# A change to a kernel

A Trainium2 kernel in raw Bass. Each change is traced through the code before it is run; then its result is given, and at the end why.

## The inputs

The reference program's inputs, by name, type and shape:

~~~text
r_dense_t: float32 [2048, 256]
ids: int32 [2048, 26]
tbl_0: float32 [12500, 64]
tbl_1: float32 [1250, 64]
tbl_2: float32 [125000, 64]
tbl_3: float32 [1000, 64]
tbl_4: float32 [1000, 64]
tbl_5: float32 [12500, 64]
tbl_6: float32 [1000, 64]
tbl_7: float32 [1250, 64]
tbl_8: float32 [12500, 64]
tbl_9: float32 [125000, 64]
tbl_10: float32 [1250, 64]
tbl_11: float32 [12500, 64]
tbl_12: float32 [1250, 64]
tbl_13: float32 [12500, 64]
tbl_14: float32 [1250, 64]
tbl_15: float32 [1250, 64]
tbl_16: float32 [1250, 64]
tbl_17: float32 [125000, 64]
tbl_18: float32 [1000, 64]
tbl_19: float32 [12500, 64]
tbl_20: float32 [1000, 64]
tbl_21: float32 [1000, 64]
tbl_22: float32 [12500, 64]
tbl_23: float32 [1250, 64]
tbl_24: float32 [12500, 64]
tbl_25: float32 [1250, 64]
W_top1: float32 [768, 512]
b_top1: float32 [512]
W_top2: float32 [512, 256]
b_top2: float32 [256]
W_top3: float32 [256, 1]
L0_rec_Wd: float32 [128, 256]
L0_rec_gd: float32 [128]
L0_rec_bd: float32 [128]
L0_rec_Ws: float32 [128, 64]
L0_rec_gs: float32 [128]
L0_rec_bs: float32 [128]
L0_rec_Wsi: float32 [32, 26]
L0_rec_gsi: float32 [32]
L0_rec_bsi: float32 [32]
L0_rec_Wl: float32 [512, 528]
L0_rec_gl: float32 [512]
L0_rec_bl: float32 [512]
~~~

## The kernel

This version passes the check below. Parts that the changes do not touch are left out, as marked.

~~~python
from contextlib import ExitStack
import numpy as np
import concourse.bass as bass
from concourse import mybir
F32 = mybir.dt.float32
F32R = mybir.dt.float32r
I32 = mybir.dt.int32
ALU = mybir.AluOpType
ACT = mybir.ActivationFunctionType
AX = mybir.AxisListType
P = 128
NF = 26
DS = 64
E = 128
PJ = 32
DD = 256
KOUT = 512
KUSE = 384
H1, H2 = 512, 256
EPS = 1e-5
BATCH = 2048
SUPERS = 4
ITERS = 4
SUPER = BATCH // SUPERS
GROUP = 64
TILES = GROUP * NF // P
CHUNKS = [(0, 4), (4, 7), (7, 10), (10, 13)]
STEPS = ITERS * len(CHUNKS)
BS = GROUP // 4
QC = PJ + 2
TW = 4 * PJ + 8
NG = PJ // 4
OFF = [sum(4 * (4 * h + 3) for h in range(g)) for g in range(NG + 1)]
XOFF, ROFF, SXOFF, ONEOFF = OFF[NG], OFF[NG] + PJ, OFF[NG] + 2 * PJ, OFF[NG] + 2 * PJ + 1
FCH = 5
FEAT = FCH * P
WINDOW = 6
BM = ONEOFF - 4 * P + 1
VECS, VN = {}, 0
for _name, _n in (("gs", 1), ("gd", 1), ("bd", 1), ("gr", 1), ("ga", FCH), ("gb", FCH), ("ba", FCH), ("bb", FCH),
                  ("gl", 3), ("bl", 3), ("b1", 4), ("b2", 2), ("w3", 2), ("rowmask", 4)):
    VECS[_name] = (VN, _n)
    VN += _n
def first_sample(i):
    return P * i // NF
def last_sample(i):
    return (P * i + P - 1) // NF
def u_pieces(k):
    out = []
    for i in range(TILES):
        a, b = max(first_sample(i), BS * k), min(last_sample(i) + 1, BS * (k + 1))
        if a < b:
            out.append((i, a, b))
    return out
def parts(name, last, each, slots):
    total, out, at = last * each, [], 0
    for i in range(len(slots)):
        end = total * (i + 1) // len(slots)
        items = []
        while at < end:
            k = at // each
            stop = min(end, (k + 1) * each)
            items.append((name, k, at - k * each, stop - k * each))
            at = stop
        out.append((slots[i], items))
    return out
SLOTS = [[] for _ in range(2 * STEPS)]
for _at, _items in ([(0, [("dense_turn", 0), ("dense_turn", 1)]), (1, [("dense_product", 0)]),
                     (2, [("x_sums", 0)]), (3, [("x_spread", 0)]),
                     (4, [("turn_gram", 0), ("turn_gram", 1)]), (5, [("turn_gram", 2), ("turn_gram", 3)]),
                     (6, [("turn_gram", 4), ("turn_gram", 5)]), (7, [("turn_gram", 6)]),
                     (8, [("turn_gram", 7), ("turn_gram", 8)]), (9, [("turn_gram", 9)]),
                     (10, [("turn_feat", 0), ("turn_feat", 1)]),
                     (11, [("turn_feat", 2), ("turn_feat", 3)]), (12, [("turn_feat", 4)])]
                    + parts("linear", 4, 15, range(13, 19))
                    + [(19, [("turn_dense", 0)]), (20, [("turn_dense", 1), ("turn_z", 0)]),
                       (21, [("turn_z", 1), ("turn_z", 2)])]
                    + parts("layer1", 4, 15, range(22, 28)) + parts("layer2", 2, 12, range(28, 31))
                    + [(31, [("layer3", 0), ("sum_x", 0)])]):
    SLOTS[_at] += _items
OF_THIS_SUPER = ("sum_x", "dense_turn", "dense_product", "x_sums", "x_spread", "move_early")
EARLY = 3
PRODUCTS = {"linear": 15, "layer1": 15, "layer2": 12}
def readers(late):
    slots = [[] for _ in range(2 * STEPS)]
    for at, items in enumerate(SLOTS):
        for name, k, *cut in items:
            for part, (stage, by) in late.items():
                if stage == name and (not cut or cut[1] == PRODUCTS[name]):
                    slots[at + by].append((part, k))
    return slots
def run_slot(stage, slots, at, s, b):
    for name, *args in slots[at]:
        if name == "sum_x" and b is None:
            continue
        of = s if name in OF_THIS_SUPER else b
        if of is not None:
            stage[name](of, *args)
def after(s, n, k=1):
    return not isinstance(s, int) or STEPS * s + n >= k
def back_to(s, n):
    if n >= 0:
        return (s, n) if not isinstance(s, int) or s < SUPERS else None
    if isinstance(s, int) and s == 0:
        return None
    return (s - 1, n + STEPS)
def build(nc, a, out):
    ctx = ExitStack()
    with ctx:
        def sb(name, shape, dt=F32):
            return ctx.enter_context(nc.sbuf_tensor(name, shape, dt))
        def psum(name, shape):
            return ctx.enter_context(nc.psum_tensor(name, shape, F32))
        def sem(name):
            return ctx.enter_context(nc.semaphore(name))
# ... lines 116 to 119 left out
        ps_b = [psum(f"ps_b{i}", [P, 512]) for i in range(2)]
        big = sb("big", [P, 3 * P + TILES * WINDOW])
        ident, center, blockmask = big[:, 0:P], big[:, P:2 * P], big[:, 2 * P:3 * P]
        window = big[:, 3 * P:].rearrange("p (i w) -> p i w", w=WINDOW)
        small = sb("small", [PJ, PJ + NF])
# ... lines 125 to 128 left out
        def vec(name):
            at, n = VECS[name]
            return vecs[:, at:at + n]
# ... lines 132 to 149 left out
        b1z = sb("b1z", [P, 4])
# ... lines 151 to 163 left out
        gram_all, gram_early = sb("gram_all", [P, PJ + 8, P]), sb("gram_early", [P, PJ + 8, 2, 4 * EARLY])
        dense = sb("dense", [P, 4, DD])
        d_hi, d_lo = sb("d_hi", [P, 2, 512], F32R), sb("d_lo", [P, 2, 512], F32R)
        xa, xb = sb("xa", [P, 512]), sb("xb", [P, 512])
        std_x, rstd_x = sb("std_x", [P, 4]), sb("rstd_x", [P, 4])
        xt = sb("xt", [P, 4, P])
        feat = sb("feat", [P, 4, FEAT])
        f_hi, f_lo = sb("f_hi", [P, FCH, 512], F32R), sb("f_lo", [P, FCH, 512], F32R)
        stats, mv = sb("stats", [P, 4, 6]), sb("mv", [P, 4, 2])
        std_o, rstd_o = sb("std_o", [P, 4]), sb("rstd_o", [P, 4])
        zn = sb("zn", [P, 4, KUSE])
        z_hi, z_lo = sb("z_hi", [P, 3, 512], F32R), sb("z_lo", [P, 3, 512], F32R)
        yrow = sb("yrow", [1, 512])
        shift_t = prod[:].rearrange("p w d -> p (w d)").rearrange("p (k e) -> p k e", k=4)
        w_raw = feat[:].rearrange("p j f -> p (j f)").rearrange("p (c m) -> p c m", c=5)
        zn_flat = zn[:].rearrange("p j k -> p (j k)")
        w2_raw = zn_flat[:, 0:4 * H2].rearrange("p (c m) -> p c m", c=4)
        bmat = zn_flat[:, 4 * H2:4 * H2 + FCH * BM].rearrange("p (c m) -> p c m", c=FCH)
        spread = scaled[0:NF].rearrange("p i g d -> p i (g d)")
        h1_hi, h1_lo = f_hi[:, 0:4, :], f_lo[:, 0:4, :]
        h2 = zn_flat[:, 0:2 * 512].rearrange("p (m b) -> p m b", m=2)
        h1f = [feat[:, m, 0:512] for m in range(4)]
        s_ids, s_dense, s_out = sem("ids_loaded"), sem("dense_loaded"), sem("out_stored")
        s_const, s_vecs, s_wl, s_w1, s_w2 = (sem("front_weights_loaded"), sem("vectors_loaded"), sem("wl_loaded"),
# ... lines 188 to 190 left out
        s_row = [[sem(f"rows_landed_{b}_{i}") for i in range(TILES)] for b in range(2)]
        pp, dp, pw, dw, s_chain = (sem("prep_pe"), sem("prep_dve"), sem("back_weights_pe"), sem("back_weights_dve"),
                                   sem("prep_chain"))
        s_tr, s_t, s_u, s_y, s_z = sem("embt_done"), sem("t_done"), sem("u_done"), sem("y_done"), sem("gram_done")
        s_dt, s_xp, s_xv, s_xs = sem("dense_turned"), sem("x_product"), sem("x_variance"), sem("rstd_x_spread")
        s_q, s_sx, s_ft, s_o = sem("gram_turned"), sem("sum_x_done"), sem("feat_turned"), sem("block_out")
        s_zt, s_et, s_h1, s_h2, s_yo = (sem("z_turned"), sem("dense_turned_again"), sem("h1_product"),
                                        sem("h2_product"), sem("y_product"))
        s_yfree = sem("y_row_free")
        a_tr, a_std, a_hi, a_sq, a_sdy, a_z = (sem("embt_copied"), sem("std_s_ready"), sem("u_high"), sem("y_squared"),
                                               sem("std_y_ready"), sem("gram_copied"))
        a_dh, a_xs, a_xd = sem("dense_high"), sem("x_squared"), sem("std_x_ready")
        a_f, a_fh, a_sdo, a_zn, a_zh, a_eh = (sem("feat_by_act"), sem("feat_high"), sem("std_o_ready"), sem("z_ready"),
                                              sem("z_high"), sem("dense_high_again"))
        a_h1, a_h2, a_yo = sem("h1_ready"), sem("h2_ready"), sem("y_row_ready")
        d_prod, d_var, d_rs, d_sc, d_lo_u = (sem("t_times_s"), sem("var_s_ready"), sem("rstd_s_ready"),
                                             sem("rows_scaled"), sem("u_low"))
        d_vy, d_ry, d_t, d_x = sem("var_y_ready"), sem("rstd_y_ready"), sem("tvec_ready"), sem("x_in_tvec")
        d_dl, d_xr, d_xr2, d_dg, d_xn, d_xt = (sem("dense_low"), sem("rstd_x_ready"), sem("rstd_x_copied"), sem("rstd_x_on_diagonal"),
                                        sem("x_normed"), sem("xt_ready"))
        d_early = sem("early_moved")
        d_f, d_fl, d_bn, d_ag, d_ro, d_zl, d_el = (sem("feat_by_dve"), sem("feat_low"), sem("stats_ready"),
                                                   sem("mean_var_ready"), sem("rstd_o_ready"), sem("z_low"),
                                                   sem("dense_low_again"))
        d_h1h, d_h1l = sem("h1_high"), sem("h1_low")
        block = ctx.enter_context(nc.Block())
        def own_block(b, j):
            return b[:, 256 * (j % 2):256 * (j % 2 + 1)].rearrange("t (c j p) -> t c j p", c=2, j=4)[:, :, j, :]
        def gram_place(n, g):
            it, k = divmod(n, 4)
            return 32 * it + 16 * g + 4 * k
        @block.sync
        def _(sp):
            sp.dma_start(ids[:], a["ids"]).then_inc(s_ids, 16)
            sp.dma_start(base[:], a["c_base"]).then_inc(s_ids, 16)
            sp.dma_start(big[:], a["c_big"]).then_inc(s_const, 16)
            sp.dma_start(wsd[:], a["Wsd"]).then_inc(s_const, 16)
# ... lines 228 to 231 left out
            def load_dense(s):
                sp.dma_start(dense[:], a["dense"][bass.ds(s * P, P), :, :]).then_inc(s_dense, 16)
            def store(b):
                sp.wait_ge(a_yo, b + 2)
                sp.dma_start(out[bass.ds(b, 1), :], yrow[0:1, :]).then_inc(s_out, 16)
                sp.wait_ge(s_out, 16 * b + 16)
                sp.sem_inc(s_yfree, 1)
# ... lines 239 to 281 left out
        def _(pe):
            def triple(dst, stationary, moving, first, last):
                (sh, sl), (mh, ml) = stationary, moving
                pe.matmul(dst, sh, mh, start=first, stop=False)
                pe.matmul(dst, sh, ml, start=False, stop=False)
                return pe.matmul(dst, sl, mh, start=False, stop=last)
# ... lines 288 to 300 left out
            def shift_rows():
                pe.wait_ge(dw, 1)
                for c in range(FCH):
                    mm = pe.matmul(ps_b[0][0:BM, :], bmat[:, c, :], w_raw[:, c, :], start=(c == 0), stop=(c == FCH - 1))
                mm.then_inc(pw, 1)
            def shift_layer1():
                pe.wait_ge(s_w1, 16)
                for m in range(4):
                    for c in range(3):
                        mm = pe.matmul(ps_b[1][:, m:m + 1], w_raw[:, c, m * P:(m + 1) * P], bl[:, c:c + 1],
                                       start=(c == 0), stop=(c == 2))
                mm.then_inc(pw, 1)
            def turn_rows(s, n):
                it, c = divmod(n, 4)
                i0, i1 = CHUNKS[c]
                if after(s, n):
                    pe.wait_ge(d_prod, s * STEPS + n)
                for i in range(i0, i1):
                    pe.wait_ge(s_row[it % 2][i], 64 * s + 32 * (it // 2 + 1))
                    mm = pe.transpose(ps_t[:, (i - i0) * P:(i - i0 + 1) * P],
                                      emb[it % 2][:, i, :, :].rearrange("p g d -> p (g d)"), ident)
                mm.then_inc(s_tr, 1)
            def times_gram(s, n):
                i0, i1 = CHUNKS[n % 4]
                pe.wait_ge(a_tr, s * STEPS + n + 1)
                for i in range(i1 - i0):
                    mm = pe.matmul(ps_t[:, i * P:(i + 1) * P], embt[:, i * P:(i + 1) * P], gram2[:],
                                   start=True, stop=True)
                mm.then_inc(s_t, 1)
# ... lines 330 to 343 left out
            def project(s, n, g):
                pe.wait_ge(a_hi, s * 2 * STEPS + 2 * n + g + 1)
                pe.wait_ge(d_lo_u, s * 2 * STEPS + 2 * n + g + 1)
                if after(s, n):
                    pe.wait_ge(d_t, s * 2 * STEPS + 2 * n + g - 1)
                pe.matmul(ps_y[g][:, :], wg_hi[:], upair[:, g, :], start=True, stop=False)
                pe.matmul(ps_y[g][:, :], wg_lo[:], ushift[:, g, :], start=False, stop=True).then_inc(s_y, 1)
            def gram_y(s, n, g):
                pe.wait_ge(d_x, s * STEPS + n + 1)
                pe.wait_ge(d_t, s * 2 * STEPS + 2 * n + g + 1)
                if after(s, n + g):
                    pe.wait_ge(a_z, s * 2 * STEPS + 2 * n + g)
                for t in range(4):
                    tv = tvec[:, n % 2, g, t, :]
                    mm = pe.matmul(ps_z[:, t // 2, (t % 2) * TW:(t % 2 + 1) * TW], tv[:, 0:4 * PJ], tv,
                                   start=True, stop=True)
                mm.then_inc(s_z, 1)
            def dense_turn(s, c):
                if c == 0:
                    pe.wait_ge(s_dense, 16 if isinstance(s, int) else 32 * s)
                if c == 0 and not isinstance(s, int):
                    pe.wait_ge(d_f, 6 * (s - 1) + 1)
                if c == 1 and not isinstance(s, int):
                    pe.wait_ge(a_yo, s)
                for j in range(4):
                    mm = pe.transpose(ps_b[1 - c][:, j * P:(j + 1) * P], dense[:, j, c * P:(c + 1) * P], ident)
                mm.then_inc(s_dt, 1)
            def dense_product(s, _):
                pe.wait_ge(d_dl, 2 * s + 2)
                for c in range(2):
                    mm = triple(ps_b[1][:, :], (wd_hi[:, c, :], wd_lo[:, c, :]), (d_hi[:, c, :], d_lo[:, c, :]),
                                c == 0, c == 1)
                mm.then_inc(s_xp, 1)
            def x_sums(s, _):
                pe.wait_ge(a_xs, s + 1)
                for j in range(4):
                    mm = pe.matmul(ps_b[0][:, j:j + 1], xa[:, j * P:(j + 1) * P], ones[:, 0:1], start=True, stop=True)
                mm.then_inc(s_xv, 1)
            def x_spread(s, _):
                pe.wait_ge(d_dg, s + 1)
                pe.matmul(ps_b[0][:, :], ones[:], xa[:], start=True, stop=True).then_inc(s_xs, 1)
            def sum_x(b, _):
                if not isinstance(b, int):
                    pe.wait_ge(a_h2, 2 * b)
                for j in range(4):
                    mm = pe.matmul(ps_b[1][:, j:j + 1], xt[:, j, :], ones[:, 0:1], start=True, stop=True)
                mm.then_inc(s_sx, 1)
            def turn_gram(b, q):
                if q == 0:
                    pe.wait_ge(a_z, 2 * STEPS * (b + 1))
                    pe.wait_ge(d_early, b + 1)
                    if isinstance(b, int):
                        pe.wait_ge(a_yo, b + 1)
                    else:
                        pe.wait_ge(d_xt, b + 2)
                elif q % 2:
                    pe.wait_ge(d_f, 6 * b + (q - 1) // 2 + 1)
                else:
                    pe.wait_ge(a_f, 5 * b + q // 2)
                for m in range(4):
                    mm = pe.transpose(ps_b[q % 2][:, m * P:(m + 1) * P], gram_all[:, 4 * q + m, :], ident)
                mm.then_inc(s_q, 1)
            def turn_feat(b, c):
                if c == 0:
                    pe.wait_ge(a_f, 5 * b + 5)
                    pe.wait_ge(d_f, 6 * b + 6)
                if c >= 2:
                    pe.wait_ge(d_fl, FCH * b + c - 1)
                for j in range(4):
                    mm = pe.transpose(ps_b[c % 2][:, j * P:(j + 1) * P], feat[:, j, c * P:(c + 1) * P], ident)
                mm.then_inc(s_ft, 1)
            def products(dst, count, first, last, operands, done):
                for at in range(first, last):
                    c, i = divmod(at, 3)
                    mm = pe.matmul(dst, *operands(c, i), start=(at == 0), stop=(at == count - 1))
                if last == count:
                    mm.then_inc(done, 1)
            def linear(b, j, first, last):
                if first == 0:
                    pe.wait_ge(d_fl, FCH * b + FCH)
                    if j >= 2:
                        pe.wait_ge(a_zn, 4 * b + j - 1)
                r = slice(j * P, (j + 1) * P)
                products(ps_b[1 - j % 2][:, :], 15, first, last,
                         lambda c, i: ((f_hi, f_hi, f_lo)[i][:, c, r], (wl_hi, wl_lo, wl_hi)[i][:, c, :]), s_o)
            def turn_dense(b, c):
                if c == 0:
                    pe.wait_ge(s_dense, 32 * b + 48 if not isinstance(b, int) else 32 * SUPERS)
                pe.wait_ge(a_zn, 4 * b + 3 + c)
                for j in range(4):
                    mm = pe.transpose(ps_b[1 - c][:, j * P:(j + 1) * P], dense[:, j, c * P:(c + 1) * P], ident)
                mm.then_inc(s_et, 1)
            def turn_z(b, c):
                if c < 2:
                    pe.wait_ge(d_el, 2 * b + c + 1)
                else:
                    pe.wait_ge(d_zl, 3 * b + 1)
                if c == 0:
                    pe.wait_ge(a_zn, 4 * b + 4)
                for j in range(4):
                    mm = pe.transpose(ps_b[1 - c % 2][:, j * P:(j + 1) * P], zn[:, j, c * P:(c + 1) * P], ident)
                mm.then_inc(s_zt, 1)
            def layer1(b, m, first, last):
                if first == 0:
                    if m == 0:
                        pe.wait_ge(d_zl, 3 * b + 2)
                    elif m == 1:
                        pe.wait_ge(d_zl, 3 * b + 3)
                    else:
                        pe.wait_ge(a_h1, 4 * b + m - 1)
                if first < 12 <= last - 1 or first == 12:
                    pe.wait_ge(d_zl, 3 * b + 3)
                r = slice(m * P, (m + 1) * P)
                products(ps_b[m % 2][:, :], 15, first, last,
                         lambda c, i: ((w1_hi, w1_hi, w1_lo)[i][:, (c + 3) % 5, r],
                                       (d_hi, d_lo, d_hi)[i][:, c, :] if c < 2 else (z_hi, z_lo, z_hi)[i][:, c - 2, :]),
                         s_h1)
            def layer2(b, m, first, last):
                if first == 0:
                    pe.wait_ge(a_h1, 4 * b + 3 + m)
                if m == 0:
                    pe.wait_ge(d_h1l, 4 * b + min(4, (last - 1) // 3 + 1))
                r = slice(m * P, (m + 1) * P)
                products(ps_b[m][:, :], 12, first, last,
                         lambda c, i: ((w2_hi, w2_hi, w2_lo)[i][:, c, r], (h1_hi, h1_lo, h1_hi)[i][:, c, :]), s_h2)
            def layer3(b, _):
                for m in range(2):
                    pe.wait_ge(a_h2, 2 * b + m + 1)
                    mm = pe.matmul(ps_b[0][0:1, :], w3[:, m:m + 1], h2[:, m, :], start=(m == 0), stop=(m == 1))
                mm.then_inc(s_yo, 1)
            stage = {"dense_turn": dense_turn, "dense_product": dense_product, "x_sums": x_sums, "x_spread": x_spread,
                     "sum_x": sum_x, "turn_gram": turn_gram, "turn_feat": turn_feat, "linear": linear,
                     "turn_z": turn_z, "turn_dense": turn_dense, "layer1": layer1, "layer2": layer2, "layer3": layer3}
            def steps(s, b, count=STEPS):
                front = s if not isinstance(s, int) or s < SUPERS else None
                for n in range(count):
                    now, last, older = back_to(s, n), back_to(s, n - 1), back_to(s, n - 2)
                    if now:
                        turn_rows(*now)
                    if last:
                        mix_features(*last)
                    run_slot(stage, SLOTS, 2 * n, front, b)
                    if now:
                        times_gram(*now)
                    if older:
                        gram_y(*older, 0)
                    if b is None and n == 3:
                        shift_rows()
                    if b is None and n == 10:
                        shift_layer1()
                    run_slot(stage, SLOTS, 2 * n + 1, front, b)
                    if last:
                        project(*last, 0)
                        project(*last, 1)
                    if older:
                        gram_y(*older, 1)
            steps(0, None)
            pe.wait_ge(dw, 3)
            sum_x(0, 0)
# ... lines 503 to 506 left out
        def _(act):
            def copy(dst, src, done=None):
                ins = nc.scalar.activation(dst, src, ACT.Copy)
                if done is not None:
                    ins.then_inc(done, 1)
            def copy_turned(s, n):
                i0, i1 = CHUNKS[n % 4]
                w = (i1 - i0) * P
                act.wait_ge(s_tr, s * STEPS + n + 1)
                nc.scalar.activation(embt[:, 0:w], ps_t[:, 0:w], ACT.Copy).then_inc(a_tr, 1)
            def root_s(s, n):
                i0, i1 = CHUNKS[n % 4]
                w = 2 * (i1 - i0)
                act.wait_ge(d_var, s * STEPS + n + 1)
                nc.scalar.activation(std_s[:, 0:w], var_s[:, 0:w], ACT.Sqrt, bias=eps[:, 0:1],
                                     scale=1.0 / E).then_inc(a_std, 1)
            def u_high(s, n, g):
                act.wait_ge(s_u, s * STEPS + n + 1)
                nc.scalar.activation(upair[0:DS, g, :], ps_u[DS * g:DS * g + DS, :], ACT.Copy)
                nc.scalar.activation(ushift[0:DS, g, :], ps_u[DS * g:DS * g + DS, :], ACT.Copy).then_inc(a_hi, 1)
            def square_y(s, n, g):
                act.wait_ge(s_y, s * 2 * STEPS + 2 * n + g + 1)
                if after(s, n):
                    act.wait_ge(d_vy, s * 2 * STEPS + 2 * n + g - 1)
                nc.scalar.activation(ysq[:, g, :], ps_y[g][:, :], ACT.Square).then_inc(a_sq, 1)
            def root_y(s, n, g):
                act.wait_ge(d_vy, s * 2 * STEPS + 2 * n + g + 1)
                nc.scalar.activation(std_y[:, g, :], var_y[:, g, :], ACT.Sqrt, bias=eps[:, 0:1],
                                     scale=1.0 / PJ).then_inc(a_sdy, 1)
            def copy_gram(s, n, g):
                act.wait_ge(s_z, s * 2 * STEPS + 2 * n + g + 1)
                if n == EARLY and g == 0 and not isinstance(s, int):
                    act.wait_ge(s_q, (NG + 2) * s)
                if n < EARLY:
                    dst = gram_early[:, :, g, 4 * n:4 * n + 4]
                else:
                    dst = gram_all[:, :, gram_place(n, g):gram_place(n, g) + 4]
                src = ps_z[:, :, 0:2 * TW].rearrange("p b (t q) -> p b t q", t=2)
                for j in range(4):
                    r = slice(32 * j, 32 * j + 32)
                    nc.scalar.activation(dst[r, 0:PJ, :].rearrange("p q (b t) -> p b t q", b=2),
                                         src[r, :, :, PJ * j:PJ * (j + 1)], ACT.Copy)
                nc.scalar.activation(dst[:, PJ:PJ + 8, :].rearrange("p q (b t) -> p b t q", b=2),
                                     src[:, :, :, 4 * PJ:TW], ACT.Copy).then_inc(a_z, 1)
            def dense_turn(s, c):
                act.wait_ge(s_dt, 2 * s + c + 1)
                nc.scalar.activation(d_hi[:, c, :], ps_b[1 - c][:, :], ACT.Copy).then_inc(a_dh, 1)
            def dense_product(s, _):
                act.wait_ge(s_xp, s + 1)
                nc.scalar.activation(xa[:], ps_b[1][:, :], ACT.Square).then_inc(a_xs, 1)
            def x_sums(s, _):
                act.wait_ge(s_xv, s + 1)
                nc.scalar.activation(std_x[:], ps_b[0][:, 0:4], ACT.Sqrt, bias=eps[:, 0:1], scale=1.0 / E).then_inc(a_xd, 1)
            def turn_gram(b, q):
                if q % 2:
                    return
                act.wait_ge(s_q, (NG + 2) * b + q + 1)
                src = ps_b[0]
                if q < NG:
                    w = 4 * q + 3
                    dst = feat[:, :, OFF[q]:OFF[q] + 4 * w].rearrange("t j (m p) -> t m j p", m=4)
                    last = nc.scalar.activation(dst, src[:, :].rearrange("t (m j p) -> t m j p", m=4, j=4)[:, :, :, 0:w],
                                                ACT.Copy)
                else:
                    for j in range(2):
                        last = nc.scalar.activation(feat[:, j, XOFF:XOFF + 2 * PJ].rearrange("t (c p) -> t c p", c=2),
                                                    own_block(src, j), ACT.Copy)
                last.then_inc(a_f, 1)
            def turn_feat(b, c):
                act.wait_ge(s_ft, FCH * b + c + 1)
                nc.scalar.activation(f_hi[:, c, :], ps_b[c % 2][:, :], ACT.Copy).then_inc(a_fh, 1)
            def linear_root(b, j):
                act.wait_ge(d_ag, 4 * b + j + 1)
                nc.scalar.activation(std_o[:, j:j + 1], mv[:, j, 1:2], ACT.Sqrt, bias=eps[:, 0:1]).then_inc(a_sdo, 1)
            def linear_out(b, j):
                act.wait_ge(d_ro, 4 * b + j + 1)
                nc.scalar.activation(zn[:, j, :], ps_b[1 - j % 2][:, 0:KUSE], ACT.Copy,
                                     scale=rstd_o[:, j:j + 1]).then_inc(a_zn, 1)
            def turn_z(b, c):
                act.wait_ge(s_zt, 3 * b + c + 1)
                nc.scalar.activation(z_hi[:, c, :], ps_b[1 - c % 2][:, :], ACT.Copy).then_inc(a_zh, 1)
            def turn_dense(b, c):
                act.wait_ge(s_et, 2 * b + c + 1)
                nc.scalar.activation(d_hi[:, c, :], ps_b[1 - c][:, :], ACT.Copy).then_inc(a_eh, 1)
            def layer1(b, m):
                act.wait_ge(s_h1, 4 * b + m + 1)
                nc.scalar.activation(h1f[m], ps_b[m % 2][:, :], ACT.Relu, bias=b1z[:, m:m + 1]).then_inc(a_h1, 1)
            def layer2(b, m):
                act.wait_ge(s_h2, 2 * b + m + 1)
                nc.scalar.activation(h2[:, m, :], ps_b[m][:, :], ACT.Relu, bias=b2[:, m:m + 1]).then_inc(a_h2, 1)
            def layer3(b, _):
                act.wait_ge(s_yo, b + 1)
                act.wait_ge(s_yfree, b + 1)
                nc.scalar.activation(yrow[0:1, :].rearrange("o (t j) -> o t j", j=4),
                                     ps_b[0][0:1, :].rearrange("o (j t) -> o t j", j=4), ACT.Copy).then_inc(a_yo, 1)
            slots = readers({"dense_turn": ("dense_turn", 0), "dense_product": ("dense_product", 0),
                             "x_sums": ("x_sums", 0), "turn_gram": ("turn_gram", 0), "turn_feat": ("turn_feat", 0),
                             "linear_root": ("linear", 1), "linear_out": ("linear", 2), "turn_z": ("turn_z", 0),
                             "turn_dense": ("turn_dense", 0), "layer1": ("layer1", 0), "layer2": ("layer2", 0),
                             "layer3": ("layer3", 0)})
            stage = {"dense_turn": dense_turn, "dense_product": dense_product, "x_sums": x_sums,
                     "turn_gram": turn_gram, "turn_feat": turn_feat, "linear_root": linear_root,
                     "linear_out": linear_out, "turn_z": turn_z,
                     "turn_dense": turn_dense, "layer1": layer1, "layer2": layer2, "layer3": layer3}
            def steps(s, b, count=STEPS):
                front = s if not isinstance(s, int) or s < SUPERS else None
                for n in range(count):
                    now, last, older = back_to(s, n), back_to(s, n - 1), back_to(s, n - 2)
                    if now:
                        copy_turned(*now)
                    if older:
                        root_y(*older, 1)
                    if last:
                        u_high(*last, 0)
                        u_high(*last, 1)
                    run_slot(stage, slots, 2 * n, front, b)
                    if older:
                        copy_gram(*older, 0)
                    if now:
                        root_s(*now)
                    run_slot(stage, slots, 2 * n + 1, front, b)
                    if last:
                        square_y(*last, 0)
                        square_y(*last, 1)
                        root_y(*last, 0)
                    if older:
                        copy_gram(*older, 1)
            act.sem_inc(a_yo, 1)
            act.sem_inc(s_yfree, 1)
            act.wait_ge(dp, 2)
            steps(0, None)
            with act.Fori(1, SUPERS) as s:
                steps(s, s - 1)
            steps(SUPERS, SUPERS - 1)
        @block.vector
        def _(dve):
            V = nc.vector
            chain = [0]
            def link(ins):
                chain[0] += 1
                ins.then_inc(s_chain, 1)
                dve.wait_ge(s_chain, chain[0])
            def pair(hi, lo, src):
                link(V.tensor_copy(hi, src))
                return V.tensor_tensor(lo, src, hi.bitcast(F32), ALU.subtract)
# ... lines 652 to 668 left out
            H = slice(DS, P)
# ... lines 670 to 713 left out
            def weights_layer1(c):
                if c == 0:
                    dve.wait_ge(pw, 2)
                    link(V.tensor_tensor(b1z[:], ps_b[1][:, 0:4], b1, ALU.add))
                if c < 3:
                    link(V.tensor_scalar(w_raw[:, c, :], w_raw[:, c, :], gl[:, c:c + 1], None, ALU.mult))
                link(pair(w1_hi[:, c, :], w1_lo[:, c, :], w_raw[:, c, :]))
            def weights_layer2():
                dve.wait_ge(s_w2, 16)
                link(pair(w2_hi[:], w2_lo[:], w2_raw))
                link(V.memset(feat[:, :, ONEOFF:FEAT], 0.0))
                V.memset(feat[:, :, ONEOFF:ONEOFF + 1], 1.0).then_inc(dw, 1)
            def u_low(s, n, g):
                dve.wait_ge(a_hi, s * 2 * STEPS + 2 * n + g + 1)
                V.tensor_tensor(upair[DS:P, g, :], ps_u[DS * g:DS * g + DS, :],
                                upair[0:DS, g, :].bitcast(F32), ALU.subtract).then_inc(d_lo_u, 1)
            def variance_s(s, n):
                it, c = divmod(n, 4)
                i0, i1 = CHUNKS[c]
                w = 2 * (i1 - i0)
                dve.wait_ge(s_t, s * STEPS + n + 1)
                V.tensor_tensor(prod[:, 0:w, :], ps_t[:, 0:w * DS].rearrange("p (w d) -> p w d", d=DS),
                                emb[it % 2][:, i0:i1, :, :].rearrange("p i g d -> p (i g) d"),
                                ALU.mult).then_inc(d_prod, 1)
                dve.wait_ge(d_prod, s * STEPS + n + 1)
                V.tensor_reduce(var_s[:, 0:w], prod[:, 0:w, :], AX.X, ALU.add).then_inc(d_var, 1)
            def scale_s(s, n):
                it, c = divmod(n, 4)
                i0, i1 = CHUNKS[c]
                w = 2 * (i1 - i0)
                dve.wait_ge(a_std, s * STEPS + n + 1)
                V.reciprocal(rstd_s[:, 0:w], std_s[:, 0:w]).then_inc(d_rs, 1)
                dve.wait_ge(d_rs, s * STEPS + n + 1)
                V.tensor_tensor(scaled[:, i0:i1, :, :].rearrange("p i g d -> p (i g) d"),
                                emb[it % 2][:, i0:i1, :, :].rearrange("p i g d -> p (i g) d"),
                                rstd_s[:, 0:w].unsqueeze(2).to_broadcast([P, w, DS]), ALU.mult).then_inc(d_sc, 1)
            def variance_y(s, n, g):
                dve.wait_ge(a_sq, s * 2 * STEPS + 2 * n + g + 1)
                V.tensor_reduce(var_y[:, g, :], ysq[:, g, :].rearrange("p (s q) -> p s q", q=PJ), AX.X,
                                ALU.add).then_inc(d_vy, 1)
            def norm_y(s, n, g):
                dve.wait_ge(a_sdy, s * 2 * STEPS + 2 * n + g + 1)
                V.reciprocal(rstd_y[:, g, :], std_y[:, g, :]).then_inc(d_ry, 1)
                dve.wait_ge(d_ry, s * 2 * STEPS + 2 * n + g + 1)
                V.tensor_tensor(tvec[:, n % 2, g, :, 0:4 * PJ].rearrange("p t (j q) -> p t j q", j=4),
                                ps_y[g][:, :].rearrange("p (t j q) -> p t j q", t=4, j=4),
                                rstd_y[:, g, :].rearrange("p (t j) -> p t j", t=4).unsqueeze(3).to_broadcast(
                                    [P, 4, 4, PJ]), ALU.mult).then_inc(d_t, 1)
            def x_column(s, n):
                if n == 0:
                    dve.wait_ge(d_xt, s + 1)
                if after(s, n, 2):
                    dve.wait_ge(s_z, s * 2 * STEPS + 2 * n - 2)
                for g in range(2):
                    t0 = gram_place(n, g)
                    last = V.tensor_copy(tvec[:, n % 2, g, :, 4 * PJ:TW:2],
                                         xt[:, :, t0:t0 + 4].rearrange("p j t -> p t j"))
                last.then_inc(d_x, 1)
            def dense_turn(s, c):
                dve.wait_ge(a_dh, 2 * s + c + 1)
                V.tensor_tensor(d_lo[:, c, :], ps_b[1 - c][:, :], d_hi[:, c, :].bitcast(F32),
                                ALU.subtract).then_inc(d_dl, 1)
            def x_sums(s, _):
                dve.wait_ge(a_xd, s + 1)
                V.reciprocal(rstd_x[:], std_x[:]).then_inc(d_xr, 1)
                dve.wait_ge(d_xr, s + 1)
                V.tensor_tensor(xa[:].rearrange("p (j t) -> p j t", j=4), ident.unsqueeze(1).to_broadcast([P, 4, P]),
                                rstd_x[:].unsqueeze(2).to_broadcast([P, 4, P]), ALU.mult).then_inc(d_dg, 1)
            def x_spread(s, _):
                dve.wait_ge(s_xs, s + 1)
                V.tensor_copy(xb[:], ps_b[0][:, :]).then_inc(d_xr2, 1)
                dve.wait_ge(d_xr2, s + 1)
                V.tensor_tensor(xb[:], ps_b[1][:, :], xb[:], ALU.mult).then_inc(d_xn, 1)
                dve.wait_ge(d_xn, s + 1)
                V.tensor_scalar(xt[:].rearrange("p j t -> p (j t)"), xb[:], gd[:, 0:1], bd[:, 0:1],
                                ALU.mult, ALU.add).then_inc(d_xt, 1)
            def move_early(s):
                if not isinstance(s, int):
                    dve.wait_ge(s_q, (NG + 2) * s)
                dve.wait_ge(a_z, 2 * STEPS * s + 2 * EARLY)
                V.tensor_copy(gram_all[:, :, 0:32].rearrange("p q (g t) -> p q g t", g=2)[:, :, :, 0:4 * EARLY],
                              gram_early[:]).then_inc(d_early, 1)
            def sum_x(b, _):
                dve.wait_ge(s_sx, b + 1)
                V.tensor_copy(feat[:, :, SXOFF:SXOFF + 1].rearrange("t j o -> t (j o)"), ps_b[1][:, 0:4]).then_inc(d_f, 1)
            def turn_gram(b, q):
                if q % 2 == 0:
                    return
                dve.wait_ge(s_q, (NG + 2) * b + q + 1)
                if q < NG:
                    w = 4 * q + 3
                    last = V.tensor_copy(feat[:, :, OFF[q]:OFF[q] + 4 * w].rearrange("t j (m p) -> t m j p", m=4),
                                         ps_b[1][:, :].rearrange("t (m j p) -> t m j p", m=4, j=4)[:, :, :, 0:w])
                else:
                    for j in range(2, 4):
                        last = V.tensor_copy(feat[:, j, XOFF:XOFF + 2 * PJ].rearrange("t (c p) -> t c p", c=2),
                                             own_block(ps_b[1], j))
                last.then_inc(d_f, 1)
            def turn_feat(b, c):
                dve.wait_ge(a_fh, FCH * b + c + 1)
                V.tensor_tensor(f_lo[:, c, :], ps_b[c % 2][:, :], f_hi[:, c, :].bitcast(F32),
                                ALU.subtract).then_inc(d_fl, 1)
            def linear(b, j):
                dve.wait_ge(s_o, 4 * b + j + 1)
                V.bn_stats(stats[:, j, :], ps_b[1 - j % 2][:, :]).then_inc(d_bn, 1)
                dve.wait_ge(d_bn, 4 * b + j + 1)
                dve.sem_inc(s_seen, 1)
                V.bn_aggr(mv[:, j, :], stats[:, j, :]).then_inc(d_ag, 1)
            def linear_rstd(b, j):
                dve.wait_ge(a_sdo, 4 * b + j + 1)
                V.reciprocal(rstd_o[:, j:j + 1], std_o[:, j:j + 1]).then_inc(d_ro, 1)
            def turn_z(b, c):
                dve.wait_ge(a_zh, 3 * b + c + 1)
                V.tensor_tensor(z_lo[:, c, :], ps_b[1 - c % 2][:, :], z_hi[:, c, :].bitcast(F32),
                                ALU.subtract).then_inc(d_zl, 1)
            def turn_dense(b, c):
                dve.wait_ge(a_eh, 2 * b + c + 1)
                V.tensor_tensor(d_lo[:, c, :], ps_b[1 - c][:, :], d_hi[:, c, :].bitcast(F32),
                                ALU.subtract).then_inc(d_el, 1)
            def layer1(b, m):
                dve.wait_ge(a_h1, 4 * b + m + 1)
                V.tensor_copy(h1_hi[:, m, :], h1f[m]).then_inc(d_h1h, 1)
                dve.wait_ge(d_h1h, 4 * b + m + 1)
                V.tensor_tensor(h1_lo[:, m, :], h1f[m], h1_hi[:, m, :].bitcast(F32), ALU.subtract).then_inc(d_h1l, 1)
            slots = readers({"dense_turn": ("dense_turn", 0), "x_sums": ("x_sums", 0), "x_spread": ("x_spread", 0),
                             "sum_x": ("sum_x", 0), "turn_gram": ("turn_gram", 0), "turn_feat": ("turn_feat", 0),
                             "linear": ("linear", 0), "linear_rstd": ("linear", 1), "turn_z": ("turn_z", 0),
                             "turn_dense": ("turn_dense", 0), "layer1": ("layer1", 1)})
            slots[10].insert(0, ("move_early",))
            stage = {"dense_turn": dense_turn, "x_sums": x_sums, "x_spread": x_spread, "move_early": move_early,
                     "sum_x": sum_x, "turn_gram": turn_gram, "turn_feat": turn_feat, "linear": linear,
                     "linear_rstd": linear_rstd, "turn_z": turn_z, "turn_dense": turn_dense, "layer1": layer1}
            def steps(s, b, count=STEPS):
                front = s if not isinstance(s, int) or s < SUPERS else None
                for n in range(count):
                    now, last = back_to(s, n), back_to(s, n - 1)
                    if last:
                        u_low(*last, 0)
                    if now:
                        variance_s(*now)
                    if last:
                        u_low(*last, 1)
                    run_slot(stage, slots, 2 * n, front, b)
                    if now:
                        scale_s(*now)
                    if last:
                        variance_y(*last, 0)
                        variance_y(*last, 1)
                    run_slot(stage, slots, 2 * n + 1, front, b)
                    if b is None:
                        if n == 2:
                            shift_matrix()
                        if 4 <= n <= 8:
                            weights_linear(n - 4)
                        if 11 <= n <= 15:
                            weights_layer1(n - 11)
                        if n == 15:
                            weights_layer2()
                    if last:
                        x_column(*last)
                        norm_y(*last, 0)
                        norm_y(*last, 1)
            steps(0, None)
            sum_x(0, 0)
            with dve.Fori(1, SUPERS) as s:
                steps(s, s - 1)
            steps(SUPERS, SUPERS - 1)
def split(link, V, tmp, dst, src, hi, lo, take_hi, take_lo):
    link(V.tensor_copy(dst, src))
    link(V.tensor_copy(hi, dst.bitcast(F32)))
    link(V.tensor_tensor(lo, src, hi, ALU.subtract))
    link(V.tensor_scalar(hi, hi, take_hi, None, ALU.mult))
    link(V.scalar_tensor_tensor(dst, lo, take_lo, hi, ALU.mult, ALU.add))
def constants():
    r = np.arange(P)
    c = {}
    row = P * np.arange(TILES)[None, :] + r[:, None]
    c["c_spread"] = (np.arange(NF)[:, None, None] == (row % NF).T[None])
    first = np.array([first_sample(i) for i in range(TILES)])
# ... lines 893 to 918 left out
def kernel(**inputs):
# ... lines 920 to 926 left out
    def place(v, where, none):
        full = np.full((FEAT,) + v.shape[1:], none, np.float32)
        full[where >= 0] = v[where[where >= 0]]
        return np.ascontiguousarray(full.reshape((FCH, P) + v.shape[1:]).swapaxes(0, 1))
    def cols(v, n):
        return np.ascontiguousarray(v.reshape(n, P).T)
# ... lines 933 to 960 left out
    for name, v in arrays.items():
        v = np.ascontiguousarray(v)
        feed[f"in_{name}"] = v
        a[name] = nc.dram_tensor(f"in_{name}", v.shape, mybir.dt.from_np(v.dtype), kind="ExternalInput").ap()
    out = nc.dram_tensor("out_y", (SUPERS, SUPER), F32, kind="ExternalOutput").ap()
# ... lines 966 to 969 left out
~~~

## The check

Each version is built for the chip and then run in the instruction-level simulator with its race detector on. The run must end, and the outputs must be finite and agree with the reference within bounds. A version can fail by a data race, a semaphore race, a deadlock, NaN or inf, wrong values, a read of memory that it has not written, or a refusal by the build. The simulator fills memory that was never written with NaN and refuses most reads of bytes that still belong to an earlier tile.

## Change 1, to the kernel above

~~~diff
--- before.py
+++ after.py
@@ -68,14 +68,13 @@
 for _at, _items in ([(0, [("dense_turn", 0), ("dense_turn", 1)]), (1, [("dense_product", 0)]),
                      (2, [("x_sums", 0)]), (3, [("x_spread", 0)]),
                      (4, [("turn_gram", 0), ("turn_gram", 1)]), (5, [("turn_gram", 2), ("turn_gram", 3)]),
-                     (6, [("turn_gram", 4), ("turn_gram", 5)]), (7, [("turn_gram", 6)]),
-                     (8, [("turn_gram", 7), ("turn_gram", 8)]), (9, [("turn_gram", 9)]),
-                     (10, [("turn_feat", 0), ("turn_feat", 1)]),
-                     (11, [("turn_feat", 2), ("turn_feat", 3)]), (12, [("turn_feat", 4)])]
-                    + parts("linear", 4, 15, range(13, 19))
-                    + [(19, [("turn_dense", 0)]), (20, [("turn_dense", 1), ("turn_z", 0)]),
-                       (21, [("turn_z", 1), ("turn_z", 2)])]
-                    + parts("layer1", 4, 15, range(22, 28)) + parts("layer2", 2, 12, range(28, 31))
+                     (6, [("turn_gram", 4), ("turn_gram", 5)]), (7, [("turn_gram", 6), ("turn_gram", 7)]),
+                     (8, [("turn_gram", 8), ("turn_gram", 9)]), (9, [("turn_dense", 0), ("turn_dense", 1)]),
+                     (10, [("turn_feat", 0), ("turn_feat", 1)]), (11, [("turn_feat", 2), ("turn_feat", 3)]),
+                     (12, [("turn_feat", 4)])]
+                    + parts("linear", 4, 15, range(12, 19))
+                    + [(20, [("turn_z", 0), ("turn_z", 1)]), (21, [("turn_z", 2)])]
+                    + parts("layer1", 4, 15, range(21, 29)) + parts("layer2", 2, 12, range(29, 31))
                     + [(31, [("layer3", 0), ("sum_x", 0)])]):
     SLOTS[_at] += _items
 OF_THIS_SUPER = ("sum_x", "dense_turn", "dense_product", "x_sums", "x_spread", "move_early")
@@ -200,7 +199,7 @@
         a_tr, a_std, a_hi, a_sq, a_sdy, a_z = (sem("embt_copied"), sem("std_s_ready"), sem("u_high"), sem("y_squared"),
                                                sem("std_y_ready"), sem("gram_copied"))
         a_dh, a_xs, a_xd = sem("dense_high"), sem("x_squared"), sem("std_x_ready")
-        a_f, a_fh, a_sdo, a_zn, a_zh, a_eh = (sem("feat_by_act"), sem("feat_high"), sem("std_o_ready"), sem("z_ready"),
+        a_f, a_fh, a_sdo, a_zh, a_eh = (sem("feat_by_act"), sem("feat_high"), sem("std_o_ready"),
                                               sem("z_high"), sem("dense_high_again"))
         a_h1, a_h2, a_yo = sem("h1_ready"), sem("h2_ready"), sem("y_row_ready")
         d_prod, d_var, d_rs, d_sc, d_lo_u = (sem("t_times_s"), sem("var_s_ready"), sem("rstd_s_ready"),
@@ -209,10 +208,10 @@
         d_dl, d_xr, d_xr2, d_dg, d_xn, d_xt = (sem("dense_low"), sem("rstd_x_ready"), sem("rstd_x_copied"), sem("rstd_x_on_diagonal"),
                                         sem("x_normed"), sem("xt_ready"))
         d_early = sem("early_moved")
-        d_f, d_fl, d_bn, d_ag, d_ro, d_zl, d_el = (sem("feat_by_dve"), sem("feat_low"), sem("stats_ready"),
+        d_f, d_fl, d_zn, d_bn, d_ag, d_ro, d_zl, d_el = (sem("feat_by_dve"), sem("feat_low"), sem("z_ready"), sem("stats_ready"),
                                                    sem("mean_var_ready"), sem("rstd_o_ready"), sem("z_low"),
                                                    sem("dense_low_again"))
-        d_h1h, d_h1l = sem("h1_high"), sem("h1_low")
+        d_h1l = sem("h1_low")
         block = ctx.enter_context(nc.Block())
         def own_block(b, j):
             return b[:, 256 * (j % 2):256 * (j % 2 + 1)].rearrange("t (c j p) -> t c j p", c=2, j=4)[:, :, j, :]
@@ -407,7 +406,9 @@
                 if c == 0:
                     pe.wait_ge(a_f, 5 * b + 5)
                     pe.wait_ge(d_f, 6 * b + 6)
-                if c >= 2:
+                if c < 2:
+                    pe.wait_ge(d_el, 2 * b + c + 1)
+                else:
                     pe.wait_ge(d_fl, FCH * b + c - 1)
                 for j in range(4):
                     mm = pe.transpose(ps_b[c % 2][:, j * P:(j + 1) * P], feat[:, j, c * P:(c + 1) * P], ident)
@@ -420,26 +421,32 @@
                     mm.then_inc(done, 1)
             def linear(b, j, first, last):
                 if first == 0:
+                    if j == 0:
+                        pe.wait_ge(d_fl, FCH * b + 4)
+                    elif j == 1:
+                        pe.wait_ge(d_fl, FCH * b + FCH)
+                    else:
+                        pe.wait_ge(d_zn, 4 * b + j - 1)
+                if first <= 12 < last:
                     pe.wait_ge(d_fl, FCH * b + FCH)
-                    if j >= 2:
-                        pe.wait_ge(a_zn, 4 * b + j - 1)
                 r = slice(j * P, (j + 1) * P)
                 products(ps_b[1 - j % 2][:, :], 15, first, last,
                          lambda c, i: ((f_hi, f_hi, f_lo)[i][:, c, r], (wl_hi, wl_lo, wl_hi)[i][:, c, :]), s_o)
             def turn_dense(b, c):
                 if c == 0:
                     pe.wait_ge(s_dense, 32 * b + 48 if not isinstance(b, int) else 32 * SUPERS)
-                pe.wait_ge(a_zn, 4 * b + 3 + c)
+                if c == 0:
+                    pe.wait_ge(a_f, 5 * b + 5)
+                else:
+                    pe.wait_ge(d_f, 6 * b + 6)
                 for j in range(4):
-                    mm = pe.transpose(ps_b[1 - c][:, j * P:(j + 1) * P], dense[:, j, c * P:(c + 1) * P], ident)
+                    mm = pe.transpose(ps_b[c][:, j * P:(j + 1) * P], dense[:, j, c * P:(c + 1) * P], ident)
                 mm.then_inc(s_et, 1)
             def turn_z(b, c):
-                if c < 2:
-                    pe.wait_ge(d_el, 2 * b + c + 1)
-                else:
+                if c == 0:
+                    pe.wait_ge(d_zn, 4 * b + 4)
+                if c == 2:
                     pe.wait_ge(d_zl, 3 * b + 1)
-                if c == 0:
-                    pe.wait_ge(a_zn, 4 * b + 4)
                 for j in range(4):
                     mm = pe.transpose(ps_b[1 - c % 2][:, j * P:(j + 1) * P], zn[:, j, c * P:(c + 1) * P], ident)
                 mm.then_inc(s_zt, 1)
@@ -451,7 +458,7 @@
                         pe.wait_ge(d_zl, 3 * b + 3)
                     else:
                         pe.wait_ge(a_h1, 4 * b + m - 1)
-                if first < 12 <= last - 1 or first == 12:
+                if first <= 12 < last:
                     pe.wait_ge(d_zl, 3 * b + 3)
                 r = slice(m * P, (m + 1) * P)
                 products(ps_b[m % 2][:, :], 15, first, last,
@@ -578,18 +585,15 @@
             def linear_root(b, j):
                 act.wait_ge(d_ag, 4 * b + j + 1)
                 nc.scalar.activation(std_o[:, j:j + 1], mv[:, j, 1:2], ACT.Sqrt, bias=eps[:, 0:1]).then_inc(a_sdo, 1)
-            def linear_out(b, j):
-                act.wait_ge(d_ro, 4 * b + j + 1)
-                nc.scalar.activation(zn[:, j, :], ps_b[1 - j % 2][:, 0:KUSE], ACT.Copy,
-                                     scale=rstd_o[:, j:j + 1]).then_inc(a_zn, 1)
             def turn_z(b, c):
                 act.wait_ge(s_zt, 3 * b + c + 1)
                 nc.scalar.activation(z_hi[:, c, :], ps_b[1 - c % 2][:, :], ACT.Copy).then_inc(a_zh, 1)
             def turn_dense(b, c):
                 act.wait_ge(s_et, 2 * b + c + 1)
-                nc.scalar.activation(d_hi[:, c, :], ps_b[1 - c][:, :], ACT.Copy).then_inc(a_eh, 1)
+                nc.scalar.activation(d_hi[:, c, :], ps_b[c][:, :], ACT.Copy).then_inc(a_eh, 1)
             def layer1(b, m):
                 act.wait_ge(s_h1, 4 * b + m + 1)
+                nc.scalar.activation(h1_hi[:, m, :], ps_b[m % 2][:, :], ACT.Relu, bias=b1z[:, m:m + 1])
                 nc.scalar.activation(h1f[m], ps_b[m % 2][:, :], ACT.Relu, bias=b1z[:, m:m + 1]).then_inc(a_h1, 1)
             def layer2(b, m):
                 act.wait_ge(s_h2, 2 * b + m + 1)
@@ -601,12 +605,12 @@
                                      ps_b[0][0:1, :].rearrange("o (j t) -> o t j", j=4), ACT.Copy).then_inc(a_yo, 1)
             slots = readers({"dense_turn": ("dense_turn", 0), "dense_product": ("dense_product", 0),
                              "x_sums": ("x_sums", 0), "turn_gram": ("turn_gram", 0), "turn_feat": ("turn_feat", 0),
-                             "linear_root": ("linear", 1), "linear_out": ("linear", 2), "turn_z": ("turn_z", 0),
+                             "linear_root": ("linear", 1), "turn_z": ("turn_z", 0),
                              "turn_dense": ("turn_dense", 0), "layer1": ("layer1", 0), "layer2": ("layer2", 0),
                              "layer3": ("layer3", 0)})
             stage = {"dense_turn": dense_turn, "dense_product": dense_product, "x_sums": x_sums,
                      "turn_gram": turn_gram, "turn_feat": turn_feat, "linear_root": linear_root,
-                     "linear_out": linear_out, "turn_z": turn_z,
+                     "turn_z": turn_z,
                      "turn_dense": turn_dense, "layer1": layer1, "layer2": layer2, "layer3": layer3}
             def steps(s, b, count=STEPS):
                 front = s if not isinstance(s, int) or s < SUPERS else None
@@ -819,30 +823,31 @@
                 dve.wait_ge(d_bn, 4 * b + j + 1)
                 dve.sem_inc(s_seen, 1)
                 V.bn_aggr(mv[:, j, :], stats[:, j, :]).then_inc(d_ag, 1)
-            def linear_rstd(b, j):
+            def linear_out(b, j):
                 dve.wait_ge(a_sdo, 4 * b + j + 1)
                 V.reciprocal(rstd_o[:, j:j + 1], std_o[:, j:j + 1]).then_inc(d_ro, 1)
+                dve.wait_ge(d_ro, 4 * b + j + 1)
+                V.tensor_scalar(zn[:, j, :], ps_b[1 - j % 2][:, 0:KUSE], rstd_o[:, j:j + 1], None,
+                                ALU.mult).then_inc(d_zn, 1)
             def turn_z(b, c):
                 dve.wait_ge(a_zh, 3 * b + c + 1)
                 V.tensor_tensor(z_lo[:, c, :], ps_b[1 - c % 2][:, :], z_hi[:, c, :].bitcast(F32),
                                 ALU.subtract).then_inc(d_zl, 1)
             def turn_dense(b, c):
                 dve.wait_ge(a_eh, 2 * b + c + 1)
-                V.tensor_tensor(d_lo[:, c, :], ps_b[1 - c][:, :], d_hi[:, c, :].bitcast(F32),
+                V.tensor_tensor(d_lo[:, c, :], ps_b[c][:, :], d_hi[:, c, :].bitcast(F32),
                                 ALU.subtract).then_inc(d_el, 1)
             def layer1(b, m):
                 dve.wait_ge(a_h1, 4 * b + m + 1)
-                V.tensor_copy(h1_hi[:, m, :], h1f[m]).then_inc(d_h1h, 1)
-                dve.wait_ge(d_h1h, 4 * b + m + 1)
                 V.tensor_tensor(h1_lo[:, m, :], h1f[m], h1_hi[:, m, :].bitcast(F32), ALU.subtract).then_inc(d_h1l, 1)
             slots = readers({"dense_turn": ("dense_turn", 0), "x_sums": ("x_sums", 0), "x_spread": ("x_spread", 0),
                              "sum_x": ("sum_x", 0), "turn_gram": ("turn_gram", 0), "turn_feat": ("turn_feat", 0),
-                             "linear": ("linear", 0), "linear_rstd": ("linear", 1), "turn_z": ("turn_z", 0),
-                             "turn_dense": ("turn_dense", 0), "layer1": ("layer1", 1)})
+                             "linear": ("linear", 0), "linear_out": ("linear", 1), "turn_z": ("turn_z", 0),
+                             "turn_dense": ("turn_dense", 0), "layer1": ("layer1", 0)})
             slots[10].insert(0, ("move_early",))
             stage = {"dense_turn": dense_turn, "x_sums": x_sums, "x_spread": x_spread, "move_early": move_early,
                      "sum_x": sum_x, "turn_gram": turn_gram, "turn_feat": turn_feat, "linear": linear,
-                     "linear_rstd": linear_rstd, "turn_z": turn_z, "turn_dense": turn_dense, "layer1": layer1}
+                     "linear_out": linear_out, "turn_z": turn_z, "turn_dense": turn_dense, "layer1": layer1}
             def steps(s, b, count=STEPS):
                 front = s if not isinstance(s, int) or s < SUPERS else None
                 for n in range(count):
~~~

### Trace

1. Hunks in order.
 - SLOTS: turn_gram 7 moves to slot 7, turn_gram 8 and 9 to slot 8, turn_dense 0 and 1 to slot 9; linear takes slots 12..18, turn_z slots 20 and 21, layer1 slots 21..28, layer2 slots 29..30.
 - Semaphores: a_zn and d_h1h go, d_zn comes.
 - PE: waits in turn_feat, linear, turn_dense (bank now ps_b[c]), turn_z, layer1.
 - ACT: linear_out goes; turn_dense reads ps_b[c]; layer1 writes h1_hi, then h1f.
 - DVE: linear_out writes zn from PSUM; turn_dense reads ps_b[c]; layer1 keeps only the subtract, and its delay goes from 1 to 0.

2. Semaphore tuple. The left side is a_f, a_fh, a_sdo, a_zh, a_eh: five names. The right side, from the changed line and the context line, is feat_by_act, feat_high, std_o_ready, z_high, dense_high_again: five. The d_ tuple has d_f, d_fl, d_zn, d_bn, d_ag, d_ro, d_zl, d_el: eight names, and eight sems in the same order. Printed uses of a_zn all sit in linear, turn_dense, turn_z and ACT linear_out, all replaced. Lines 239 to 281 are left out and could hold a wait of SP on some semaphore; they are not guessed at.

3. Dense buffer: who reloads it? turn_dense needs `s_dense >= 32*b+48`, so dense is loaded twice per super. The loader is in left-out lines; its waits are presumably on s_dt and s_et. With turn_dense earlier (slot 9 instead of 19), does the second load come in time? For s=1, dense_turn runs in slot 0 on `s_dense >= 32`, and b=0 needs 48 at slot 9, a reload of block b's data after dense_turn(s). The next front load, for s=2, needs 64 at slot 0 of the next super. The counts 16, 32, 48, 64 stay in order. Loads depend on s_dt and s_et, not on slots, as far as is printed. An SP program order such as load, store(b), load would matter: store(b) waits for a_yo of b. If the second load stood behind a store, the old position in slot 19 would also precede layer3 in slot 31, so the passing order already avoids that.

4. d_hi and d_lo. Old writers: front dense_turn in slot 0, and turn_dense in slots 19 and 20. Readers on PE: dense_product in slot 1 and layer1. Does turn_dense's ACT write of d_hi at slot 9 follow dense_product's reads? ACT waits s_et; PE issued turn_dense after x_spread, which waited d_dg, which follows a_xd, s_xv, a_xs and s_xp. So dense_product is complete. For d_lo, DVE waits a_eh, which follows s_et. In the other direction, the next front dense_turn (slot 0 of s+1) writes d_hi after s_dt; PE c=0 waits `d_f 6*(s-1)+1`, c=1 `a_yo >= s`. The d_hi write for c=0 is on ACT, whose layer3 for the previous b precedes it and waited s_yo, later than all layer1 products. Closed.

5. Turn_gram slots. Order of q stays 0..9. PE at q=8 waits `a_f 5b+4`, given by q=6; q=9 waits `d_f 6b+5`: d_f counts sum_x plus q=1,3,5,7, so 5. ps_b[1] free. After q=9, turn_dense c=0 writes ps_b[0] and waits `a_f 5b+5`: q=8's copy finished. c=1 writes ps_b[1] and waits `d_f 6b+6`: q=9's copy finished. Turn_feat c=0 writes ps_b[0], waits `d_el 2b+1`; DVE's subtract of ps_b[0] follows ACT's through a_eh. c=1 waits `2b+2`. c=2 waits `d_fl 5b+1`, good. feat itself: c=0 waits a_f and d_f fully. Zero and ones columns in feat are considered in step 9.

6. Deadlock over slot order. PE in slot 8: turn_gram 8, 9. ACT's turn_gram has delay 0, so slot 8; DVE's is the same. Within PE slot 8, q=8 waits a_f from q=6 (slot 7), q=9 waits d_f from q=7 (slot 7). PE slot 7: q=7 waits `d_f 6b+4` from q=5, slot 6. Engine streams: ACT in slot 7 is run after copy_gram(older,0) and root_s(now). root_s waits DVE variance_s, which waits s_t from times_gram, issued by PE before slot 2n+1. Good. ACT slot 8 = 2n with n=4 precedes copy_gram(older,0), and PE issues slot 8 before times_gram. ACT u_high(last) waits s_u from mix_features, before the slot. DVE before slot 8: variance_s(now) waits s_t, which PE issues after slot 2n. So PE's slot 2n must not wait on DVE work of the same slot 2n. In slot 8 PE q=8 waits a_f (ACT slot 7), q=9 waits d_f q=7 (DVE slot 7). Good. Odd slots: PE slot 9 waits `a_f 5b+5` (ACT slot 8) and `d_f 6b+6` (DVE slot 8). DVE slot 8 runs after variance_s(4), whose s_t PE issued before slot 9. Good.

7. Slot 10 (even): turn_feat 0 and 1 wait d_el from DVE slot 9, fine: DVE slot 9 precedes its norm_y, and its earlier waits (variance_y on a_sq) need s_y from project(last), which PE issues after slot 2n+1.
 That is a cycle candidate: DVE runs variance_y(last,g) before slot 2n+1; PE issues project(last) after its slot 2n+1. So PE's odd slots must also not wait on same-slot DVE work; PE slot 9 does not. Slot 11: turn_feat 2 waits `d_fl 5b+1`, 3 waits 5b+2, both DVE slot 10. DVE slot 10 follows variance_s(5), before. Slot 12: turn_feat 4 waits `d_fl 5b+3` (slot 11). Then the added linear piece in slot 12.

8. parts("linear",4,15,range(12,19)): total 60, 7 slots. Ends: 8, 17, 25, 34, 42, 51, 60. Slot 12: j=0, 0..8. PE waits for j=0 first: `d_fl 5b+4`. That is turn_feat 3's subtract, DVE slot 11, before slot 12. Products 0..7 use c=0..2. Slot 13: j=0 from 8 to 15, `first <= 12 < last` waits 5b+5: DVE slot 12, reached after variance_s(6), whose s_t PE issued before slot 13. Good. Bank: linear j=0 writes ps_b[1]; turn_feat 3 used ps_b[1] and d_fl 5b+4 frees it. Turn_feat 4 is on ps_b[0]; j=1 writes ps_b[0] and waits 5b+5. Good. The interleaved groups are single per bank.
 - j=1 pieces: 15..17 in slot 13, 17..25 in slot 14, 25..30 in slot 15. j=2: 30..34 in slot 15 (0..4), slot 16 34..42 (4..12), slot 17 42..45 (12..15). j=3: 45..51 slot 17 (0..6), slot 18 (6..15).
 - j=0 ends in slot 13: DVE linear (stats) slot 13, ACT root slot 14, DVE linear_out slot 14. j=2 starts in PE slot 15 and waits `d_zn 4b+1`, DVE slot 14. DVE slot 14 needs a_sdo from ACT slot 14 (even, before root_s(7)); ACT's earlier u_high waits s_u, before. ACT slot 14 waits d_ag from DVE slot 13. Fine.
 - j=1 ends in slot 15: out in slot 16. j=3 starts in slot 17, waits `d_zn 4b+2`: DVE slot 16, after variance_s(8), fine. j=2 ends slot 17, out slot 18; j=3 ends slot 18, out slot 19.

9. Order of DVE within slot 14 and after: stats then linear_out of different j. ACT linear_root at slot 19 waits d_ag from DVE slot 18. ACT root j=2 and DVE linear j=3 in slot 18: readers inserts linear j=2 into slot 17; at slot 18 DVE has ("linear_out",2) and ("linear",3), in list order: items of SLOTS[17] come first, so out 2 first, waiting on ACT slot 18, which needs slot 17's d_ag. Fine.
 Does the last tenant of zn_flat, h2 of b-1, have readers done? layer3's read precedes s_yo; DVE linear_out follows s_o, issued by PE after layer3 of b-1, with completion in order for matmuls. h1f aliases feat columns 0:512 and SXOFF and ONEOFF: OFF[8] = 4*(3+7+...+31) = 544, so h1f does not touch the constant columns.

10. Turn_z in slot 20: c=0 waits `d_zn 4b+4` from DVE slot 19; fine. c=0 writes ps_b[1] (linear j=3 at ps_b[0], j=2 at ps_b[1]); c=1 writes ps_b[0]; both covered by d_zn 4b+4, since DVE's PSUM reads complete with it (bn_stats earlier awaited by d_bn). Slot 21: c=2 writes ps_b[1], waits `d_zl 3b+1` from DVE slot 20. Then layer1 m=0 starts in slot 21.

11. parts("layer1",4,15,range(21,29)): 8 slots, ends 60k/8: 7, 15, 22, 30, 37, 45, 52, 60. Slot 21: m=0, 0..7, waits `d_zl 3b+2`: ps_b[0] free and z c=1 ready, from DVE slot 20. Products at 0..6 use c = 0..2: d c=0,1 and z c-2=0. Ready. Slot 22: 7..15, `7<=12<15` waits 3b+3, DVE slot 21; slot 22 even, DVE slot 21 precedes. Needs z chunk 1 at at=9..11: 3b+2 covered. m=1 slot 23: 0..7 waits 3b+3, ps_b[1] free. m=2 in slot 25 waits `a_h1 4b+1`, from ACT slot 22. m=3 in slot 27 waits 4b+2 (slot 24). d_hi and d_lo readiness: PE waited d_el in turn_feat. Good.

12. ACT layer1: two activations, h1_hi without an increment, then h1f with a_h1. DVE reads h1_hi after a_h1. Are the two ACT completions ordered? The existing u_high uses the same form: upair written without increment, a_hi on the second, and project reads upair after a_hi. ScalarE is a strict FIFO, and the Trainium skill's warning about same-engine reads concerns an op reading the previous one's result; here neither reads the other. Would h1_hi in F32R from Relu equal rounding of h1f? The Relu writes fp32 rounded into F32R, as u_high does with Copy; h1_lo takes the residue against the stored value.
 h1_hi aliases f_hi[:,0:4]: the last readers are linear's products, complete long before. h1_lo aliases f_lo likewise. h1f overwrites feat: last read by turn_feat. Relu with F32R output is on the same class of operand as Copy with F32R output.

13. layer2: total 24 over slots 29, 30: m=0 in 29, m=1 in 30. m=0 waits `a_h1 4b+3` and `d_h1l 4b + min(4, 11//3+1)=4`. d_h1l for m=3 is DVE layer1 delay 0: layer1 m=3 ends slot 28, DVE slot 28. PE slot 29 waits on it; DVE slot 28 = 2n with n=14 runs after variance_s(14), s_t issued by PE before slot 29. Good. a_h1 4b+4 comes with it. m=1 writes ps_b[1], waits `a_h1 4b+4`: freed. m=0's bank ps_b[0] was read by m=2, a_h1 4b+3. DVE no longer reads PSUM there. layer3 in slot 31: h2 waits, ACT slots 29 and 30; sum_x waits a_h2 2b: ps_b[1] is read by h2 m=1 (a_h2 2b' + 2) and layer3 waits it first.

14. Count waits elsewhere: front items. x_spread DVE reads ps_b[0] and ps_b[1]; turn_gram q=0 waits a_yo or d_xt. Unchanged. b None: run_slot skips back stages. Weight prep aliases zn and feat before; DVE linear_out follows the prep's `link` waits on s_chain, and ACT's new h1 writes follow dp and the whole chain.
 Race detector on zn: DVE linear_out write of zn versus PE turn_z reads of b-1: transitive through s_o. Against layer2's h2 write by ACT of zn_flat (after turn_z): ACT waits s_h2, after PE's turn_z. h2 (ACT write) then DVE zn write next b: PE waited a_h2 before layer3, and s_o follows. Ordered.

15. move_early in DVE slot 10 and `turn_gram` q=0 at slot 4: d_early b+1 was made in the previous super. move_early for s waits `s_q 10*s`, i.e. all ten turns of b done, PE slot 8. Fine. copy_gram at n==EARLY waits `s_q >= 10*s`; older = n, so it runs at step 5 after slot 10, and PE reached slot 8 at step 4. Fine.

16. Operand legality of the new tensor_scalar: one PSUM input, a `[P,1]` fp32 SBUF pointer, SBUF output. rstd_o is awaited on d_ro. Legal.

17. Weighing: the riskiest new access is turn_dense's overwrite of ps_b[0] and d_hi in slot 9, closed by `pe.wait_ge(a_f, 5 * b + 5)` and by PE's earlier d_dg wait. The next is h1_hi's unsignalled ACT write, leaning on the in-order ScalarE queue as u_high does. What remains open is SP's left-out lines and whether they order the second dense load without depending on later slots. No fault follows from the printed lines, so a pass is forecast.

Verdict before the run: it passes the check (chance of passing: 80 in 100).

### Result

The version passed the check.

## Why change 1 passed

A near version deadlocked:

~~~text
DeadlockException: Deadlock detected!
simulate(): machine quiescent with 39 timeline(s) still parked — deadlock:
  core 0 I-2349: parked on SemWait { wait: SyncWait { sync_type: semaphore, id: 202, ant_name: Some("h1_low"), wait_mode: sem_ge_reg, wait_value: None, wait_reg: Some("PE_tmp_2047") }, receive_overhead_ns: 29 }
  core 0 I-326: parked on SemWait { wait: SyncWait { sync_type: semaphore, id: 181, ant_name: Some("rows_scaled"), wait_mode: sem_ge_reg, wait_value: None, wait_reg: Some("Pool_tmp_323") }, receive_overhead_ns: 8 }
[cut]
~~~

From that version to this one:

~~~diff
--- before.py
+++ after.py
@@ -844,5 +844,5 @@
                              "sum_x": ("sum_x", 0), "turn_gram": ("turn_gram", 0), "turn_feat": ("turn_feat", 0),
                              "linear": ("linear", 0), "linear_out": ("linear", 1), "turn_z": ("turn_z", 0),
-                             "turn_dense": ("turn_dense", 0), "layer1": ("layer1", 1)})
+                             "turn_dense": ("turn_dense", 0), "layer1": ("layer1", 0)})
             slots[10].insert(0, ("move_early",))
             stage = {"dense_turn": dense_turn, "x_sums": x_sums, "x_spread": x_spread, "move_early": move_early,
~~~

The tightest place is the hand-over of `h1_lo` to `layer2`. `parts("layer1", 4, 15, range(21, 29))` ends m=3 in slot 28. `parts("layer2", 2, 12, range(29, 31))` gives slot 29 all 12 products of m=0, so PE waits there for `d_h1l` at 4b + min(4, 11 // 3 + 1) = 4b + 4. With `"layer1": ("layer1", 0)` DVE makes that increment in slot 28. Ahead of it stands `variance_s` of step 14, whose `s_t` PE issues before slot 29.

The near version has delay 1, so the same work falls in DVE slot 29, behind `variance_y(*last, 0)` and `variance_y(*last, 1)`. These need `a_sq`, `square_y` needs `s_y`, and PE issues `project(*last, ...)` only after its slot 29. PE is parked on `h1_low`, which closes the cycle. The message names that wait; the `variance_y` link comes from the code and is likely. The parked `rows_scaled` wait is likely downstream.

The rule comes from the code's program order: a wait in a PE odd slot may not need DVE work of the same slot. The older kernel kept delay 1 safely, because m=3 ended in slot 27, DVE finished in slot 28, and PE first asked for 4b + 4 in slot 29.

The trace in hindsight. Step 13 decided it, using the odd-slot rule found in step 7.

Step 9 is false in "stats then linear_out of different j": the two meet in slot 18 alone, and linear_out 2 comes before the stats of j=3, as the step's own later lines say. Step 13 is false in "DVE no longer reads PSUM there": DVE `layer1` read `h1f` in SBUF before the change too.

Step 3 rested on left-out SP lines; the result settles that doubt for the simulator. Step 12 leaned on ScalarE's FIFO and on `u_high` for the unsignalled `h1_hi` write. The race detector accepted it; completion order on a chip is not run. Step 17 named `turn_dense` as riskiest and passed over the delay of `layer1`.

To carry over. When work is packed into fewer slots of a hand-made schedule, recompute for each PE wait the slot in which the other engine makes the increment, and check what that engine waits for ahead of it in program order. Here one slot of reader delay separates a pass from a deadlock.
